# A change to a kernel

A Trainium2 kernel in Tile for eight cores. Each change is traced through the code before it is run; then its result is given, and at the end why.

## The reference

~~~python
import numpy as np
import jax
import jax.numpy as jnp
def _softmax(x, axis=-1):
    return jax.nn.softmax(x, axis=axis)
def _gelu(x):
    return jax.nn.gelu(x, approximate=True)
def _silu(x):
    return jax.nn.silu(x)
def _sigmoid(x):
    return jax.nn.sigmoid(x)
def _layernorm(x, axis=-1, eps=1e-05):
    m = jnp.mean(x, axis=axis, keepdims=True)
    v = jnp.var(x, axis=axis, keepdims=True)
    return (x - m) / jnp.sqrt(v + eps)
def _scatter_add(tgt, idx, src, axis=0):
    return tgt.at[idx].add(src)
def _segment_sum(src, seg, n):
    return jax.ops.segment_sum(src, seg, n)
kernel_name = 'mk_flamingo_gated_d1_seqx_r4_51d8a4'
def setup_float32(seed: int=0):
    np.random.seed(seed)
    _w = jnp.asarray
    def _rec_inputs():
        import jax
        import jax.numpy as jnp
        _rk = jax.random.key(0)
        x = -0.0002928 + 1 * jax.random.normal(jax.random.fold_in(_rk, 1), (16, 256, 256), jnp.float32)
        _lenS = 256 - jax.random.randint(jax.random.fold_in(_rk, 7), (16,), 0, max(1, 256 // 4) + 1, jnp.int32)
        _lenS2 = 256 - jax.random.randint(jax.random.fold_in(_rk, 8), (16,), 0, max(1, 256 // 4) + 1, jnp.int32)
        _ctx_1024P = jax.random.normal(jax.random.fold_in(_rk, 11), (16, 16, 256), jnp.float32)
        _ctx_1024c = jax.random.dirichlet(jax.random.fold_in(_rk, 511), 0.3 * jnp.ones((16,), jnp.float32), (16, 256))
        _ctx_1024t = jnp.einsum('bsk,bkd->bsd', _ctx_1024c, _ctx_1024P)
        _ctx_1024t = _ctx_1024t * jax.lax.rsqrt(jnp.mean(jnp.square(_ctx_1024t)) + 1e-12) * 0.953939
        ctx_1024 = -1.39393e-06 + 0.999914 * (_ctx_1024t + 0.3 * jax.random.normal(jax.random.fold_in(_rk, 611), (16, 256, 256), jnp.float32))
        _g = jax.random.normal(jax.random.fold_in(_rk, 9001), (2, 1), jnp.float32)
        _g = jnp.sign(_g) * jnp.maximum(jnp.abs(_g), 1.0) + (_g == 0) * 1.0
        g_xattn = _g[0]
        g_ffn = _g[1]
        return (x, ctx_1024, g_xattn, g_ffn)
    x, ctx_1024, g_xattn, g_ffn = _rec_inputs()
    def _L0_xattn_setup():
        import jax, jax.numpy as jnp
        import numpy as np
        EMBD = 256
        NUM_HEAD = 16
        HEAD = EMBD // NUM_HEAD
        key = jax.random.key(0)
        ks = jax.random.split(key, 9)
        B, S, D = (2, 512, EMBD)
        s = 1.0 / np.sqrt(D)
        return {'q': jax.random.normal(ks[0], (B, S, D), jnp.float32), 'k': jax.random.normal(ks[1], (B, S, D), jnp.float32), 'v': jax.random.normal(ks[2], (B, S, D), jnp.float32), 'Wq': jax.random.uniform(ks[3], (D, D), jnp.float32, -s, s), 'bq': jax.random.uniform(ks[4], (D,), jnp.float32, -s, s), 'Wk': jax.random.uniform(ks[5], (D, D), jnp.float32, -s, s), 'bk': jax.random.uniform(ks[6], (D,), jnp.float32, -s, s), 'Wv': jax.random.uniform(ks[7], (D, D), jnp.float32, -s, s), 'bv': jax.random.uniform(ks[8], (D,), jnp.float32, -s, s)}
    _L0_xattn_all = _L0_xattn_setup()
    _L0_xattn_in = {k: v for k, v in _L0_xattn_all.items() if k in ('Wq', 'bq', 'Wk', 'bk', 'Wv', 'bv')}
    del _L0_xattn_all
    def _L0_ffn_setup():
        import jax, jax.numpy as jnp
        import numpy as np
        TOP_K = 2
        key = jax.random.key(0)
        k1, k2, k3, k4, k5 = jax.random.split(key, 5)
        B, S, D, F, E = (2, 256, 256, 512, 8)
        return {'x': jax.random.normal(k1, (B, S, D), dtype=jnp.float32), 'router_kernel_DE': jax.random.normal(k2, (D, E), dtype=jnp.float32) * 0.02, 'kernel_gating_EDF': jax.random.normal(k3, (E, D, F), dtype=jnp.float32) * 0.02, 'kernel_up_EDF': jax.random.normal(k4, (E, D, F), dtype=jnp.float32) * 0.02, 'kernel_down_EFD': jax.random.normal(k5, (E, F, D), dtype=jnp.float32) * 0.02}
    _L0_ffn_all = _L0_ffn_setup()
    _L0_ffn_in = {k: v for k, v in _L0_ffn_all.items() if k in ('router_kernel_DE', 'kernel_gating_EDF', 'kernel_up_EDF', 'kernel_down_EFD')}
    del _L0_ffn_all
    return {'x': x, 'ctx_1024': ctx_1024, 'g_xattn': g_xattn, 'g_ffn': g_ffn, 'L0_xattn_Wq': _L0_xattn_in['Wq'], 'L0_xattn_bq': _L0_xattn_in['bq'], 'L0_xattn_Wk': _L0_xattn_in['Wk'], 'L0_xattn_bk': _L0_xattn_in['bk'], 'L0_xattn_Wv': _L0_xattn_in['Wv'], 'L0_xattn_bv': _L0_xattn_in['bv'], 'L0_ffn_router_kernel_DE': _L0_ffn_in['router_kernel_DE'], 'L0_ffn_kernel_gating_EDF': _L0_ffn_in['kernel_gating_EDF'], 'L0_ffn_kernel_up_EDF': _L0_ffn_in['kernel_up_EDF'], 'L0_ffn_kernel_down_EFD': _L0_ffn_in['kernel_down_EFD']}
def reference_float32(x, ctx_1024, g_xattn, g_ffn, L0_xattn_Wq, L0_xattn_bq, L0_xattn_Wk, L0_xattn_bk, L0_xattn_Wv, L0_xattn_bv, L0_ffn_router_kernel_DE, L0_ffn_kernel_gating_EDF, L0_ffn_kernel_up_EDF, L0_ffn_kernel_down_EFD):
    import jax
    import jax.numpy as jnp
    def _L0_xattn_ref(q, k, v, Wq, bq, Wk, bk, Wv, bv):
        import jax, jax.numpy as jnp
        import numpy as np
        EMBD = 256
        NUM_HEAD = 16
        HEAD = EMBD // NUM_HEAD
        B, S, D = q.shape
        H, Hd = (NUM_HEAD, HEAD)
        qp = jnp.einsum('bsd,ed->bse', q, Wq) + bq
        kp = jnp.einsum('bsd,ed->bse', k, Wk) + bk
        vp = jnp.einsum('bsd,ed->bse', v, Wv) + bv
        qp = qp.reshape(B, S, H, Hd).transpose(0, 2, 1, 3)
        kp = kp.reshape(B, S, H, Hd).transpose(0, 2, 1, 3)
        vp = vp.reshape(B, S, H, Hd).transpose(0, 2, 1, 3)
        score = jnp.einsum('bhqd,bhkd->bhqk', qp, kp) / jnp.sqrt(jnp.float32(Hd))
        attn = jax.nn.softmax(score, axis=-1)
        out = jnp.einsum('bhqk,bhkd->bhqd', attn, vp)
        return out.transpose(0, 2, 1, 3).reshape(B, S, H * Hd)
    def _L0_ffn_ref(x, router_kernel_DE, kernel_gating_EDF, kernel_up_EDF, kernel_down_EFD):
        import jax, jax.numpy as jnp
        import numpy as np
        TOP_K = 2
        E = router_kernel_DE.shape[-1]
        x = x.astype(jnp.float32)
        logits_BSE = jnp.einsum('BSD,DE->BSE', x, router_kernel_DE)
        probs_BSE = jax.nn.softmax(logits_BSE.astype(jnp.float32), axis=-1)
        weights_BSK, indices_BSK = jax.lax.top_k(probs_BSE, TOP_K)
        norm_weights_BSK = jax.nn.softmax(weights_BSK, axis=-1)
        one_hot_BSKE = jax.nn.one_hot(indices_BSK, num_classes=E, dtype=x.dtype)
        full_weights_BSE = jnp.sum(one_hot_BSKE * norm_weights_BSK[..., None], axis=2)
        gating_BSEF = jnp.einsum('BSD,EDF->BSEF', x, kernel_gating_EDF)
        act_BSEF = jax.nn.silu(gating_BSEF)
        up_BSEF = jnp.einsum('BSD,EDF->BSEF', x, kernel_up_EDF)
        fuse_BSEF = act_BSEF * up_BSEF
        down_BSED = jnp.einsum('BSEF,EFD->BSED', fuse_BSEF, kernel_down_EFD)
        out_BSD = jnp.einsum('BSED,BSE->BSD', down_BSED, full_weights_BSE)
        return out_BSD.astype(jnp.float32)
    x = x + jnp.tanh(g_xattn[0]) * _L0_xattn_ref(_layernorm(x, axis=-1), ctx_1024, ctx_1024, L0_xattn_Wq, L0_xattn_bq, L0_xattn_Wk, L0_xattn_bk, L0_xattn_Wv, L0_xattn_bv)
    x = x + jnp.tanh(g_ffn[0]) * _L0_ffn_ref(_layernorm(x, axis=-1), L0_ffn_router_kernel_DE, L0_ffn_kernel_gating_EDF, L0_ffn_kernel_up_EDF, L0_ffn_kernel_down_EFD)
    return x
_drawn_inputs = setup_float32
def setup_float32(seed=0):
    import zlib
    import numpy as np
    out = dict(_drawn_inputs(seed))
    spreads = {}
    factors = {'L0_xattn_bq': 8.0,
     'L0_xattn_bk': 8.0,
     'L0_ffn_router_kernel_DE': 4.214,
     'L0_ffn_kernel_gating_EDF': 3.675,
     'L0_ffn_kernel_up_EDF': 3.643,
     'L0_ffn_kernel_down_EFD': 3.638}
    for name, (base, spread) in spreads.items():
        noise = np.random.default_rng([zlib.crc32(name.encode()), seed]).standard_normal(out[name].shape)
        drawn = base * np.exp(spread * noise) if base else spread * noise
        out[name] = jnp.asarray(drawn.astype(out[name].dtype))
    for name, factor in factors.items():
        out[name] = (out[name] * factor).astype(out[name].dtype)
    return out
def setup_inputs():
    return {k: jnp.asarray(v).astype(jnp.bfloat16) for k, v in setup_float32(0).items()}
def reference(**inputs):
    out = reference_float32(**{k: v.astype(jnp.float32) for k, v in inputs.items()})
    return jax.tree.map(lambda v: v.astype(jnp.bfloat16), out)
~~~

## The kernel

This version passes the check below. Parts that the changes do not touch are left out, as marked.

~~~python
import concourse.bass as bass
import concourse.tile as tile
from concourse import mybir
F32 = mybir.dt.float32
BF16 = mybir.dt.bfloat16
AF = mybir.ActivationFunctionType
OP = mybir.AluOpType
AX = mybir.AxisListType
PSUM = bass.MemoryType.PSUM
P = 128
D = 256
H = 16
HD = 16
E = 8
F = 512
C = 128
EPS = 1e-5
def input_shard_spec():
    ax = ("core_a", "core_b", "hbm")
    return {"x": (ax, None, None), "ctx_1024": (ax, None, None)}
def kernel(tc, ins, outs):
    nc = tc.nc
# ... lines 23 to 28 left out
    ET = mybir.EngineType
    with ExitStack() as st:
        const = st.enter_context(tc.tile_pool(name="const", bufs=1))
        wpool = st.enter_context(tc.tile_pool(name="wpool", bufs=1))
        act = st.enter_context(tc.tile_pool(name="act", bufs=1))
        work = st.enter_context(tc.tile_pool(name="work", bufs=2))
        ps_m = st.enter_context(tc.tile_pool(name="ps_m", bufs=2, space=PSUM))
        ps_x = tc.tile_pool(name="ps_x", bufs=1, space=PSUM)
        ps_xp = ps_x.__enter__()
        def ctile(pool, shape, dt, name):
            return pool.tile(shape, dt, name=name, tag=name)
        def wtile(shape, dt, name, bufs=2):
            return work.tile(shape, dt, name=name, tag=name, bufs=bufs)
        def psum_m(shape, dt):
            return ps_m.tile(shape, dt, name="pm", tag="m")
        xbank = [ps_xp.tile([P, 512], F32, name=f"xb{i}", tag=f"xb{i}") for i in range(6)]
# ... lines 45 to 58 left out
        tg = ctile(const, [P, 2], F32, "tg")
        dume = ctile(const, [P, 1], F32, "dume")
        warm = ctile(const, [P, 512], BF16, "warm")
# ... lines 62 to 69 left out
        x1 = ctile(act, [P, 2, 2, D], F32, "x1")
        mine = ctile(act, [P, 2, 2, D], BF16, "mine")
# ... lines 72 to 88 left out
        V, A, T, G = nc.vector, nc.scalar, nc.tensor, nc.gpsimd
        MS = tc.manual_schedule(engines={ET.PE, ET.Activation, ET.DVE, ET.Pool, ET.SP})
        MS.__enter__()
        def ldw(eng, n):
            eng.dma_start(out=w_in[n][:], in_=ins["L0_xattn_" + n].rearrange("(k p) d -> p k d", p=P))
        def ldx(b):
            nc.sync.dma_start(out=xt[:, b], in_=x[b].rearrange("(p j) d -> p j d", j=2))
        def ldc(b):
            nc.sync.dma_start(out=ct[:, b], in_=ctx[b].rearrange("(p j) d -> p j d", j=2))
# ... lines 98 to 126 left out
        for e in range(E):
# ... lines 128 to 135 left out
            wd.append(d_)
        def vcopy(out, in_):
            V.tensor_copy(out=out, in_=in_)
        def acopy(out, in_):
            A.copy(out=out, in_=in_)
        def ln_stats(srcs, tagp):
# ... lines 142 to 153 left out
        def ln_apply(dst, srcs, mv, rs, eng=None):
            for j, s in enumerate(srcs):
                (eng or V).tensor_scalar(out=dst[:, j], in0=s, scalar1=mv[:, j, 0:1], scalar2=rs[:, j:j + 1],
                                op0=OP.subtract, op1=OP.mult)
        def w_transposes(n, dst, ev):
            pt = psum_m([P, 2, D], BF16)
            for dk in range(2):
                for ek in range(2):
                    T.transpose(out=pt[:, dk, ek * P:(ek + 1) * P], in_=w_in[n][:, ek, dk * P:(dk + 1) * P],
                                identity=ident[:])
            ev(out=dst[:], in_=pt[:])
        def xpose(src, b, dst, ev):
            pt = psum_m([P, 2, 2, P], BF16)
            for j in range(2):
                for dk in range(2):
                    T.transpose(out=pt[:, dk, j], in_=src[:, j, dk * P:(dk + 1) * P], identity=ident[:])
            ev(out=dst[:, :, 2 * b:2 * b + 2], in_=pt[:])
        def wq_of(dk, g):
            return wqT[:, dk, g * P:(g + 1) * P]
        def wk_of(dk, g):
            return wkT[:, dk, g * P:(g + 1) * P]
# ... lines 175 to 190 left out
        def qmask(b, vs, g=None, eng=None):
            for v in vs:
                gs = slice(0, 2) if g is None else g
                (eng or V).tensor_scalar(out=qT[:, b, v, gs], in0=qraw[:, b, gs], scalar1=hmask[:, v:v + 1],
                                         scalar2=None, op0=OP.mult)
        def vproj(b):
            pv = psum_m([P, 2, D], F32)
            for j in range(2):
                for dk in range(2):
                    T.matmul(pv[:, j], lhsT=cT[:, dk, 2 * b + j], rhs=wvT[:, dk], start=(dk == 0), stop=(dk == 1))
            o, i_ = va[:, b, :, :, 0:HD], pv[:].rearrange("p j (h i) -> p j h i", h=H)
            if b == 0:
                V.tensor_scalar(out=o, in0=i_, scalar1=tg[:, 0:1], scalar2=None, op0=OP.mult)
            else:
                A.activation(o, i_, AF.Copy, scale=tg[:, 0:1])
        for i in range(5):
            T.matmul(xbank[4][:], lhsT=warm[:, 0:P], rhs=warm[:], start=True, stop=True)
        def xtile(i, bf):
            t = xbank[i]
            return lambda shape, dt: t[:].rearrange("p (g t) -> p g t", g=2)[:, 0:shape[1]]
        mv0, rs0 = ln_stats([xt[:, 0, j] for j in range(2)], "1")
        G.memset(tri[:], 1.0)
# ... lines 213 to 216 left out
        G.memset(ones[:], 1.0)
        G.iota(iotac[:], pattern=[[1, C], [0, E]], base=0, channel_multiplier=0, allow_small_or_imprecise_dtypes=True)
        G.iota(iota8[:], pattern=[[1, E]], base=0, channel_multiplier=0, allow_small_or_imprecise_dtypes=True)
        w_transposes("Wk", wkT, vcopy)
        xpose(ct[:, 0], 0, cT, acopy)
        w_transposes("Wq", wqT, acopy)
        pb = psum_m([P, 4, 2], BF16)
        for g in range(4):
            T.transpose(out=pb[:, g, 0:1], in_=(bqrow, bkrow)[g // 2][:, (g % 2) * P:(g % 2 + 1) * P],
                        identity=ident[0:1, 0:1])
        xn0 = wtile([P, 2, D], BF16, "xn")
        ln_apply(xn0, [xt[:, 0, j] for j in range(2)], mv0, rs0)
        vcopy(out=bqk[:], in_=pb[:, :, 0])
        V.tensor_tensor(out=mb0[:], in0=bqk[:, 0:1], in1=hmask[:, 0:1], op=OP.mult)
        proj(0, kT, wk_of, cT, xtile(2, 0), 0, 2, "aa")
        xpose(xn0, 0, xnT, vcopy)
        w_transposes("Wv", wvT, acopy)
        pq = proj(0, qT, wq_of, xnT, xtile(0, 0), 0, 1, "")
        pr_ = proj(0, qT, wq_of, xnT, xtile(3, 0), 0, 1, "")
        A.activation(qT[:, 0, 0, 0], pq[:, 0], AF.Identity, scale=hmask[:, 0:1], bias=mb0[:, 0:1])
        V.tensor_scalar(out=qT[:, 0, 1, 0], in0=pr_[:, 0], scalar1=bqk[:, 0:1], scalar2=hmask[:, 1:2],
                        op0=OP.add, op1=OP.mult)
        A.activation(qraw[:, 0, 0], pq[:, 0], AF.Identity, bias=bqk[:, 0:1])
        proj(0, qT, wq_of, xnT, xtile(1, 0), 1, 1, "v")
        qmask(0, range(2, 4), 0)
        A.activation(tg[:, 0:1], gt[:, 0:1], AF.Tanh)
        ps_x.__exit__(None, None, None)
        ps_o = st.enter_context(tc.tile_pool(name="ps_o", bufs=1, space=PSUM, reuse_waits="tile"))
        ps_s = tc.tile_pool(name="ps_s", bufs=2, space=PSUM, reuse_waits="tile")
        ps_sp = ps_s.__enter__()
        def psum_s(shape, dt=F32):
            return ps_sp.tile(shape, dt, name="sc", tag="sc")
        def psum_o(i):
            return ps_o.tile([P, 512], F32, name=f"po{i}", tag=f"po{i}")
        mv1 = {}
        po = {}
        def scores(b, hp):
            G_, v2 = divmod(hp, 4)
            sc = psum_s([P, 2, 2, 2 * P])
            for i in range(2):
                for kt in range(2):
                    T.matmul(sc[:, i, kt], lhsT=kT[:, b, G_, kt * P:(kt + 1) * P], rhs=qT[:, b, 2 * v2 + i, G_],
                             start=True, stop=True)
            pr = wtile([P, 2, 2, 2 * P], BF16, "pr", 6)
            A.activation(pr[:], sc[:], AF.Exp, scale=0.25)
            return pr
        def po_view(b, G_):
            if (b, G_) not in po:
                po[b, G_] = psum_o(G_)
            return po[b, G_][:, 0:2 * 8 * (HD + 1)].rearrange("p (j h i) -> p j h i", j=2, h=8)
        def av(b, hp, pr):
            G_, v2 = divmod(hp, 4)
            pov = po_view(b, G_)
            for i in range(2):
                h = 8 * G_ + 2 * v2 + i
                for j in range(2):
                    for kt in range(2):
                        T.matmul(pov[:, j, h % 8], lhsT=pr[:, i, kt, j * P:(j + 1) * P], rhs=va[:, b, kt, h],
                                 start=(kt == 0), stop=(kt == 1))
        def attn_out(b, G_):
            pov = po_view(b, G_)
            rl = wtile([P, 2, 8], F32, "rl")
            V.reciprocal(out=rl[:], in_=pov[:, :, :, HD])
            at = wtile([P, 2, 8, HD], F32, "at")
            V.tensor_tensor(out=at[:], in0=pov[:, :, :, 0:HD],
                            in1=rl[:].unsqueeze(3).to_broadcast([P, 2, 8, HD]), op=OP.mult)
            d0 = 8 * HD * G_
            V.tensor_tensor(out=x1[:, b, :, d0:d0 + 8 * HD], in0=at[:].rearrange("p j h i -> p j (h i)"),
                            in1=xb[:, b, :, d0:d0 + 8 * HD], op=OP.add)
            V.tensor_copy(out=den[:, b, G_], in_=pov[:, :, :, HD])
        def range_check():
            cl = wtile([P, 4 * H], F32, "cl")
            dv = den[:].rearrange("p b g j h -> p (b g j h)")
            V.tensor_scalar(out=cl[:], in0=dv, scalar1=1e-25, scalar2=1e25, op0=OP.max, op1=OP.min)
            V.tensor_tensor(out=cl[:], in0=cl[:], in1=dv, op=OP.is_equal)
            V.tensor_reduce(out=okm[:], in_=cl[:], axis=AX.X, op=OP.min)
        def flags():
            pk = psum_m([P, 1], F32)
            T.matmul(pk[:], lhsT=ones[:], rhs=okm[:], start=True, stop=True)
            f2 = wtile([1, 1], F32, "f2")
            nm = wtile([1, 2], F32, "nm")
            V.tensor_scalar(out=f2[:], in0=pk[0:1, :], scalar1=P - 0.5, scalar2=2.0, op0=OP.is_lt, op1=OP.mult)
            V.tensor_reduce(out=nm[:], in_=nraw[:], axis=AX.X, op=OP.max)
            V.tensor_scalar(out=code[:], in0=nm[:], scalar1=C + 0.5, scalar2=f2[:, 0:1], op0=OP.is_gt, op1=OP.add)
            V.tensor_reduce(out=codef[:], in_=code[:].unsqueeze(1).to_broadcast([1, 16, 2]), axis=AX.X, op=OP.max)
        def share_flags():
            cc.remote_dma_broadcast_einops(codes[:], codef[:], remote_sem=cc.sems[3], repeat="R p f -> S p R f")
        def any_flag():
            cc.wait_inc(cc.sems[3], 16, acquire=[codes[:]])
            V.tensor_reduce(out=gcode[:], in_=codes[:].rearrange("p r f -> p (r f)"), axis=AX.X, op=OP.max)
        def route_steps(b, big):
            R = {}
            def s0():
                ptf = psum_m([P, 2, 2, P], F32)
                for j in range(2):
                    for dk in range(2):
                        T.transpose(out=ptf[:, dk, j], in_=x1[:, b, j, dk * P:(dk + 1) * P], identity=identf[:])
                x1T = wtile([P, 2, 2, P], F32, "x1T")
                big(out=x1T[:], in_=ptf[:])
                R["x1T"] = x1T
                R["mv"], R["rs"] = ln_stats([x1[:, b, j] for j in range(2)], "2")
            def s1():
                pl = psum_m([P, 2, E], F32)
                for j in range(2):
                    for dk in range(2):
                        T.matmul(pl[:, j], lhsT=R["x1T"][:, dk, j], rhs=wrc[:, dk], start=(dk == 0), stop=(dk == 1))
                lg = wtile([P, 2, E], F32, "lg")
                vcopy(out=lg[:], in_=pl[:])
                mx = wtile([P, 2, 8], F32, "mx")
                ix = wtile([P, 2, 8], U32, "ix")
                for j in range(2):
                    V.max(out=mx[:, j], in_=lg[:, j])
                for j in range(2):
                    V.max_index(out=ix[:, j], in_max=mx[:, j], in_values=lg[:, j])
                ixf = wtile([P, 2, 2], F32, "ixf")
                vcopy(out=ixf[:], in_=ix[:, :, 0:2])
                E12 = wtile([P, 2, 2, E], F32, "E12")
                V.tensor_tensor(out=E12[:].rearrange("p j k e -> p (j k) e"),
                                in0=iota8[:].unsqueeze(1).to_broadcast([P, 4, E]),
                                in1=ixf[:].rearrange("p j k -> p (j k)").unsqueeze(2).to_broadcast([P, 4, E]),
                                op=OP.is_equal)
                m2 = wtile([P, 2, E], BF16, "m2")
                V.tensor_tensor(out=m2[:], in0=E12[:, :, 0], in1=E12[:, :, 1], op=OP.add)
                hi = wtile([P, 2, D], BF16, "hi", 4)
                ln_apply(hi, [x1[:, b, j] for j in range(2)], R["mv"], R["rs"], G)
                zz = wtile([P, 2, 8], F32, "zz")
                G.tensor_tensor(out=zz[:], in0=mx[:], in1=mx[:, :, 0:1].to_broadcast([P, 2, 8]), op=OP.subtract)
                G.tensor_tensor(out=zz[:], in0=zz[:], in1=R["rs"][:].unsqueeze(2).to_broadcast([P, 2, 8]), op=OP.mult)
                R.update(m2=m2, E12=E12, hi=hi, zz=zz)
            def s2():
                m2 = R["m2"]
                pp = psum_m([P, 3, E], F32)
                T.matmul(pp[:, 0], lhsT=tri[:], rhs=m2[:, 0], start=True, stop=True)
                T.matmul(pp[:, 1], lhsT=ones[:], rhs=m2[:, 0], start=True, stop=False)
                T.matmul(pp[:, 1], lhsT=tri[:], rhs=m2[:, 1], start=False, stop=True)
                for j in range(2):
                    T.matmul(pp[:, 2], lhsT=ones[:], rhs=m2[:, j], start=(j == 0), stop=(j == 1))
# ... lines 354 to 358 left out
                S = wtile([P, 2, C, E], BF16, "S")
                for j in range(2):
                    V.tensor_tensor(out=S[:, j], in0=iotac[:], in1=pos[:, j].unsqueeze(1).to_broadcast([P, C, E]),
                                    op=OP.is_equal)
                R.update(pos=pos, nn=nn, S=S)
            def s3():
                tz = wtile([P, 2, 8], F32, "tz")
                A.activation(tz[:], R["zz"][:], AF.Tanh, scale=0.5)
                dn = wtile([P, 2, 8], F32, "dn")
                V.tensor_scalar(out=dn[:], in0=tz[:], scalar1=-1.0, scalar2=1.0, op0=OP.mult, op1=OP.add)
                V.reciprocal(out=dn[:], in_=dn[:])
                es = wtile([P, 2, 8], F32, "es")
                V.scalar_tensor_tensor(out=es[:], in0=tz[:], scalar=1.0, in1=dn[:], op0=OP.add, op1=OP.mult)
                p1 = wtile([P, 2], F32, "p1")
                V.tensor_reduce(out=p1[:], in_=es[:], axis=AX.X, op=OP.add)
                V.reciprocal(out=p1[:], in_=p1[:])
                dd = wtile([P, 2], F32, "dd")
                V.scalar_tensor_tensor(out=dd[:], in0=es[:, :, 1], scalar=-1.0, in1=p1[:], op0=OP.add, op1=OP.mult)
                R["dd"] = dd
            def s4():
                th = wtile([P, 2], F32, "th")
                A.activation(th[:], R["dd"][:], AF.Tanh, scale=-0.5)
                w12 = wtile([P, 2, 2], F32, "w12")
                G.tensor_scalar(out=w12[:, :, 0], in0=th[:], scalar1=0.5, scalar2=0.5, op0=OP.mult, op1=OP.add)
                G.tensor_scalar(out=w12[:, :, 1], in0=th[:], scalar1=-0.5, scalar2=0.5, op0=OP.mult, op1=OP.add)
                wa = wtile([P, 2, 2, E], F32, "wa")
                G.tensor_tensor(out=wa[:].rearrange("p j k e -> p (j k) e"),
                                in0=R["E12"][:].rearrange("p j k e -> p (j k) e"),
                                in1=w12[:].rearrange("p j k -> p (j k)").unsqueeze(2).to_broadcast([P, 4, E]),
                                op=OP.mult)
                wt = wtile([P, 2, E], BF16, "wt", 4)
                G.tensor_tensor(out=wt[:], in0=wa[:, :, 0], in1=wa[:, :, 1], op=OP.add)
                R["wt"] = wt
            return R, [s0, s1, s2, s3, s4]
        def gather(R, eg, evs):
            if eg == 0:
                R["xg"] = wtile([P, 2, E, C], BF16, "xg")
            for m in range(2):
                pg = psum_m([P, 4, C], F32)
                for j in range(2):
                    T.matmul(pg[:], lhsT=R["hi"][:, j, m * P:(m + 1) * P],
                             rhs=R["S"][:, j, :, 4 * eg:4 * eg + 4].rearrange("p c e -> p e c"),
                             start=(j == 0), stop=(j == 1))
                evs[m](out=R["xg"][:, m, 4 * eg:4 * eg + 4], in_=pg[:])
        def slot_weights(R):
            pw = psum_m([P, E], F32)
            for e in range(E):
                for j in range(2):
                    T.matmul(pw[:, e:e + 1], lhsT=R["S"][:, j, :, e], rhs=R["wt"][:, j, e:e + 1],
                             start=(j == 0), stop=(j == 1))
            R["wsl"] = wtile([P, E], F32, "wsl")
            vcopy(out=R["wsl"][:], in_=pw[:])
        def scat_t(R, eg, ev):
            if eg == 0:
                R["ST"] = wtile([P, E, 2, P], BF16, "ST")
            pt = psum_m([P, 4, 2, P], BF16)
            for ei in range(4):
                for j in range(2):
                    T.transpose(out=pt[:, ei, j], in_=R["S"][:, j, :, 4 * eg + ei], identity=ident[:])
            ev(out=R["ST"][:, 4 * eg:4 * eg + 4], in_=pt[:])
        def load_counts(b, R):
            _, regs = nc.values_load_multi_w_load_instructions(
                R["nn"][0:1, 0:E], engines=[ET.PE], min_val=1, max_val=C,
                skip_runtime_bounds_check_because="clamped to [1, C] where it is computed")
            sh = [T.shape_register(8 * b + e) for e in range(E)]
            for q in range(2):
                T.move_shape(sh[4 * q:4 * q + 4], [[(1, regs[4 * q + i])] for i in range(4)])
            R["sh"] = sh
        def ffn_in(R, e):
            pgu = fbank[e % 2]
            for gu, w in ((0, wg), (1, wu)):
                for f in range(4):
                    for dk in range(2):
                        o, r = pgu[gu][:, f], R["xg"][:, dk, e]
                        o, r = o.shape_from_register(R["sh"][e]), r.shape_from_register(R["sh"][e])
                        T.matmul(o, lhsT=w[e][:, dk, f * P:(f + 1) * P], rhs=r, start=(dk == 0), stop=(dk == 1))
            sg = wtile([P, 4, C], BF16, "sg", 3)
            A.activation(sg[:], pgu[0][:], AF.Silu)
            hT = wtile([P, 4, C], BF16, "hT", 4)
            V.tensor_tensor(out=hT[:], in0=pgu[1][:], in1=sg[:], op=OP.mult)
            return hT
        def ffn_out(R, e, hT):
            if e == 0:
                R["ys"] = wtile([P, E, D], BF16, "ys")
            py = psum_m([P, D], F32)
            for f in range(4):
                T.matmul(py[:], lhsT=hT[:, f], rhs=wd[e][:, f], start=(f == 0), stop=(f == 3))
            A.activation(R["ys"][:, e], py[:], AF.Copy, scale=R["wsl"][:, e:e + 1])
        def scatter(R, e):
            if e == 0:
                R["pf"] = [psum_o(0), psum_o(1)]
            for j in range(2):
                T.matmul(R["pf"][j][:, 0:D], lhsT=R["ST"][:, e, j], rhs=R["ys"][:, e], start=(e == 0), stop=(e == E - 1))
        def finish(b, R):
            for j in range(2):
                V.scalar_tensor_tensor(out=mine[:, b, j], in0=R["pf"][j][:, 0:D], scalar=tg[:, 1:2], in1=x1[:, b, j],
                                       op0=OP.mult, op1=OP.add)
        def stage_weights(e):
            g_, u_, d_ = wtile([P, 2, F], BF16, "sw_g", 1), wtile([P, 2, F], BF16, "sw_u", 1), wtile([P, 4, D], BF16, "sw_d", 1)
            one = bass.ds(e, 1)
            nc.sync.dma_start(out=g_[:], in_=ins["L0_ffn_kernel_gating_EDF"][one].rearrange("o (k p) f -> p (o k) f", p=P))
            nc.sync.dma_start(out=u_[:], in_=ins["L0_ffn_kernel_up_EDF"][one].rearrange("o (k p) f -> p (o k) f", p=P))
            nc.sync.dma_start(out=d_[:], in_=ins["L0_ffn_kernel_down_EFD"][one].rearrange("o (k p) d -> p (o k) d", p=P))
            return g_, u_, d_
        def swiglu(ws, xin, k):
            pgu = fbank[k]
            for gu in range(2):
                for f in range(4):
                    for dk in range(2):
                        T.matmul(pgu[gu][:, f], lhsT=ws[gu][:, dk, f * P:(f + 1) * P], rhs=xin[:, dk],
                                 start=(dk == 0), stop=(dk == 1))
            sg = wtile([P, 4, C], BF16, "sgr", 1)
            A.activation(sg[:], pgu[0][:], AF.Silu)
            hT = wtile([P, 4, C], BF16, "hTr", 1)
            V.tensor_tensor(out=hT[:], in0=pgu[1][:], in1=sg[:], op=OP.mult)
            py = psum_m([P, D], F32)
            for f in range(4):
                T.matmul(py[:], lhsT=hT[:, f], rhs=ws[2][:, f], start=(f == 0), stop=(f == 3))
            return py
        def overflow(b, R):
            mxn = wtile([1, 8], F32, "mxn")
            mxi = wtile([1, 8], U32, "mxi")
            V.max(out=mxn[:], in_=nraw[:, b])
            V.max_index(out=mxi[:], in_max=mxn[:], in_values=nraw[:, b])
            ni = wtile([1, 8], I32, "ni")
            V.tensor_copy(out=ni[:], in_=mxn[:])
            ei = wtile([1, 8], I32, "ei")
            V.tensor_copy(out=ei[:], in_=mxi[:])
            for k in range(3):
                n = nc.values_load(ni[0:1, k:k + 1], min_val=0, max_val=2 * P,
                                   skip_runtime_bounds_check_because="counts of 256 tokens")
                with tc.If(n > C):
                    e = nc.values_load(ei[0:1, k:k + 1], min_val=0, max_val=E - 1,
                                       skip_runtime_bounds_check_because="index of one of E values")
                    ws = stage_weights(e)
                    pc = wtile([P, 2], F32, "pc")
                    wc = wtile([P, 2], BF16, "wc")
                    V.tensor_scalar(out=pc[:], in0=R["pos"][:, :, bass.ds(e, 1)].rearrange("p j o -> p (j o)"),
                                    scalar1=-float(C), scalar2=None, op0=OP.add)
                    V.tensor_copy(out=wc[:], in_=R["wt"][:, :, bass.ds(e, 1)].rearrange("p j o -> p (j o)"))
                    S2 = wtile([P, 2, C], BF16, "S2")
                    ST2 = wtile([P, 2, P], BF16, "ST2")
                    xg2 = wtile([P, 2, C], BF16, "xg2")
                    for j in range(2):
                        V.tensor_scalar(out=S2[:, j], in0=iotac[:, :, 0], scalar1=pc[:, j:j + 1], scalar2=None,
                                        op0=OP.is_equal)
                    pg = psum_m([P, 2, C], F32)
                    for m in range(2):
                        for j in range(2):
                            T.matmul(pg[:, m], lhsT=R["hi"][:, j, m * P:(m + 1) * P], rhs=S2[:, j],
                                     start=(j == 0), stop=(j == 1))
                    acopy(out=xg2[:], in_=pg[:])
                    pw = psum_m([P, 1], F32)
                    for j in range(2):
                        T.matmul(pw[:], lhsT=S2[:, j], rhs=wc[:, j:j + 1], start=(j == 0), stop=(j == 1))
                    ws2 = wtile([P, 1], F32, "ws2")
                    vcopy(out=ws2[:], in_=pw[:])
                    pt = psum_m([P, 2, P], BF16)
                    for j in range(2):
                        T.transpose(out=pt[:, j], in_=S2[:, j], identity=ident[:])
                    vcopy(out=ST2[:], in_=pt[:])
                    py = swiglu(ws, xg2, 0)
                    ys2 = wtile([P, D], BF16, "ys2")
                    A.activation(ys2[:], py[:], AF.Copy, scale=ws2[:, 0:1])
                    pa = psum_m([P, 2, D], F32)
                    for j in range(2):
                        T.matmul(pa[:, j], lhsT=ST2[:, j], rhs=ys2[:], start=True, stop=True)
                    for j in range(2):
                        V.scalar_tensor_tensor(out=mine[:, b, j], in0=pa[:, j], scalar=tg[:, 1:2], in1=mine[:, b, j],
                                               op0=OP.mult, op1=OP.add)
        def safe_attention():
            qv, kv = qT[:].rearrange("p b v g t -> p (b v g) t"), kT[:].rearrange("p b g t -> p (b g) t")
            vv = va[:].rearrange("p b kt h i -> p kt b h i")
            with tc.For_i(0, 2, 1) as b:
                with tc.For_i(0, 8, 1) as v:
                    for G_ in range(2):
                        qc, kc = wtile([P, 2 * P], BF16, "qc"), wtile([P, 2 * P], BF16, "kc")
                        vcopy(out=qc[:], in_=qv[:, bass.ds(b * 16 + v * 2 + G_, 1)].rearrange("p o t -> p (o t)"))
                        vcopy(out=kc[:], in_=kv[:, bass.ds(b * 2 + G_, 1)].rearrange("p o t -> p (o t)"))
                        hd = v + 8 * G_
                        for j in range(2):
                            ps = psum_m([P, 2 * P], F32)
                            T.matmul(ps[:], lhsT=qc[:, j * P:(j + 1) * P], rhs=kc[:], start=True, stop=True)
                            nm = wtile([P, 1], F32, "rnm")
                            V.tensor_reduce(out=nm[:], in_=ps[:], axis=AX.X, op=OP.max)
                            V.tensor_scalar(out=nm[:], in0=nm[:], scalar1=-0.25, scalar2=None, op0=OP.mult)
                            ex = wtile([P, 2, P], BF16, "rex")
                            A.activation(ex[:], ps[:].rearrange("p (k t) -> p k t", k=2), AF.Exp, scale=0.25,
                                         bias=nm[:, 0:1])
                            pt = psum_m([P, 2, P], BF16)
                            for kt in range(2):
                                T.transpose(out=pt[:, kt], in_=ex[:, kt], identity=ident[:])
                            pT = wtile([P, 2, P], BF16, "rpT")
                            vcopy(out=pT[:], in_=pt[:])
                            pv = psum_m([P, HD + 1], F32)
                            for kt in range(2):
                                T.matmul(pv[:], lhsT=pT[:, kt],
# ... lines 556 to 590 left out
        def load_code(at):
            return nc.values_load(at, min_val=0, max_val=3,
                                  skip_runtime_bounds_check_because="a sum of 2 * (0 or 1) and 0 or 1")
        def rare(b, R):
            cv = load_code(code[0:1, b:b + 1])
            with tc.If(cv > 0):
                with tc.If(cv < 2) as cmp:
                    overflow(b, R)
                with cmp.Else():
                    if b == 0:
                        safe_attention()
                    dense_experts(b)
# ... lines 603 to 610 left out
        def send(b, parts, cc, sems, enter):
            for arm in tc.SwitchCoreId(engines=[ET.Pool, ET.SP], n=128):
                rank = arm.logical % 8
                base = arm.logical - rank
                if rank:
                    info = get_peer_info(arm.pa, pa_of[base])
                    for sem, js in zip(sems, parts):
                        cc.remote_dma(every[:, b, rank, js], mine[:, b, js],
                                      remote_sem=sem, pid=info.peer_pid, routing_id=info.peer_routing_id,
                                      dma_engine_mask=info.peer_dma_mask)
                else:
                    if enter:
                        cc.wait_entry_barrier(synchronizes=[])
                    nc.sync.dma_start(out=ov[b][:, 0], in_=mine[:, b])
                    total = sum(bin(get_peer_info(pa_of[base + r], arm.pa).peer_dma_mask).count("1")
                                for r in range(1, 8))
# ... lines 627 to 629 left out
        def b1_stats():
            mv1["s"] = ln_stats([xt[:, 1, j] for j in range(2)], "1")
        def b1_xn():
            mv1["xn"] = wtile([P, 2, D], BF16, "xn")
            ln_apply(mv1["xn"], [xt[:, 1, j] for j in range(2)], *mv1["s"])
        def xb_prep():
            G.tensor_scalar(out=tbv[:], in0=bvb[:], scalar1=tg[:, 0:1], scalar2=None, op0=OP.mult)
            for b in range(2):
                for j in range(2):
                    G.tensor_tensor(out=xb[:, b, j], in0=xt[:, b, j], in1=tbv[:], op=OP.add)
            G.tensor_copy(out=wrf[:], in_=wr[:])
        def router_centre():
            pwm = psum_m([P, E], F32)
            for dk in range(2):
                T.matmul(pwm[:], lhsT=onesf[:], rhs=wrf[:, dk], start=(dk == 0), stop=(dk == 1))
            V.tensor_tensor(out=wrc[:], in0=wrf[:], in1=pwm[:].unsqueeze(1).to_broadcast([P, 2, E]), op=OP.subtract)
        R0, r0 = route_steps(0, vcopy)
        R1, r1 = route_steps(1, acopy)
        def p1(dst, w_of, src, engs):
            return lambda: proj(1, dst, w_of, src, psum_m, 0, 2, engs)
        def dummy(b, G_, n=1):
            def f():
                for _ in range(n):
                    po_view(b, G_)
                    T.matmul(po[b, G_][:, 272:512], lhsT=warm[:, 0:P], rhs=warm[:, 0:240], start=True, stop=True)
            return f
        fill = {
            0: [lambda: qmask(0, range(4, 8), 0), lambda: qmask(0, range(4, 8), 1, G), lambda: vproj(0), b1_stats],
            1: [lambda: xpose(ct[:, 1], 1, cT, acopy), xb_prep, lambda: qmask(0, range(0, 2), 1), b1_xn,
                lambda: qmask(0, range(2, 4), 1)],
            3: [lambda: xpose(mv1["xn"], 1, xnT, vcopy)],
            4: [p1(kT, wk_of, cT, "av"), dummy(0, 0, 1)],
            5: [p1(qT, wq_of, xnT, "aa"), lambda: attn_out(0, 0)],
            6: [lambda: vproj(1), lambda: qmask(1, range(4, 8), 1, G), lambda: qmask(1, range(0, 4))],
            7: [lambda: qmask(1, range(4, 8), 0), router_centre],
            8: [lambda: attn_out(0, 1), dummy(1, 0, 1)],
            9: [dummy(1, 0, 1)],
            10: [r0[0]],
            11: [r0[1]],
            12: [dummy(1, 0, 2)],
            13: [r0[2], lambda: attn_out(1, 0)],
            14: [lambda: load_counts(0, R0)],
            15: [lambda: gather(R0, 0, (vcopy, acopy)), r0[3]],
        }
        avs = {2: (0, 1), 3: (2,), 4: (3,), 5: (4,), 6: (5,), 7: (6,), 8: (7,), 9: (8,), 10: (9,), 11: (10,), 12: (11,), 13: (12,), 14: (13,)}
        prs = {}
        N = 16
        prs[0] = scores(0, 0)
        for p in range(N):
            if p + 1 < N:
                prs[p + 1] = scores((p + 1) // 8, (p + 1) % 8)
            for q in avs.get(p, ()):
                av(q // 8, q % 8, prs.pop(q))
            for f in fill.get(p, ()):
                f()
        av(1, 6, prs.pop(14))
        av(1, 7, prs.pop(15))
        A.activation(dume[:], dume[:], AF.Silu)
        r0[4]()
        attn_out(1, 1)
        ps_s.__exit__(None, None, None)
        ps_f = st.enter_context(tc.tile_pool(name="ps_f", bufs=1, space=PSUM, reuse_waits="tile"))
        fbank = [[ps_f.tile([P, 4, C], F32, name=f"f{i}{k}", tag=f"f{i}{k}") for k in range(2)] for i in range(2)]
        for fb in fbank:
            for f_ in fb:
                T.matmul(f_[:], lhsT=warm[:, 0:P], rhs=warm[:], start=True, stop=True)
        A.activation(tg[:, 1:2], gt[:, 1:2], AF.Tanh)
        RR = (R0, R1)
        mfill = {
            0: [lambda: gather(R0, 1, (vcopy, acopy))],
            1: [lambda: scat_t(R0, 0, vcopy), lambda: slot_weights(R0)],
            2: [r1[0], range_check],
            3: [r1[1], lambda: scat_t(R0, 1, acopy)],
            4: [r1[2]],
            5: [flags],
            6: [lambda: load_counts(1, R1), lambda: gather(R1, 0, (acopy, vcopy)), r1[3]],
            7: [lambda: gather(R1, 1, (acopy, vcopy)), r1[4]],
            8: [lambda: slot_weights(R1), lambda: scat_t(R1, 0, vcopy)],
            9: [lambda: scat_t(R1, 1, acopy)],
        }
        sfill = {11: (), 12: (8, 9)}
        hs = {}
        for s in range(2 * E + 3):
            if s == 6:
                cm = tc.collective(replica_groups=[list(range(8))], shared_outs=[every[:], codes[:]], sems=4)
                cc = cm.__enter__()
                share_flags()
            if s == 12:
                any_flag()
            if s == 15:
                gv = load_code(gcode[0:1, 0:1])
            if s < 2 * E:
                hs[s] = ffn_in(RR[s // E], s % E)
            for f in mfill.get(s, ()):
                f()
            if 0 <= s - 2 < 2 * E:
                ffn_out(RR[(s - 2) // E], (s - 2) % E, hs.pop(s - 2))
            for q in sfill.get(s, (s - 3,) if s >= 3 else ()):
                scatter(RR[q // E], q % E)
                if q == E - 1:
                    finish(0, R0)
                    MS.__exit__(None, None, None)
                    send(0, [slice(0, 2)], cc, cc.sems[0:1], True)
                    MS = tc.manual_schedule(engines={ET.PE, ET.Activation, ET.DVE, ET.Pool, ET.SP})
                    MS.__enter__()
        finish(1, R1)
        MS.__exit__(None, None, None)
        send(1, [slice(0, 1), slice(1, 2)], cc, cc.sems[1:3], True)
        cm.__exit__(None, None, None)
        with tc.If(gv > 0, preferred_fallthrough_block=False):
            rare(0, R0)
            rare(1, R1)
            with tc.collective(replica_groups=[list(range(8))], shared_outs=[every[:]], sems=2) as cc:
                for b in range(2):
                    send(b, [slice(0, 2)], cc, cc.sems[b:b + 1], b == 0)
~~~

## The check

Each version is built for the chip and then run in the instruction-level simulator with its race detector on. The run must end, and the outputs must be finite and agree with the reference within bounds. A version can fail by a data race, a semaphore race, a deadlock, NaN or inf, wrong values, a read of memory that it has not written, or a refusal by the build. The simulator fills memory that was never written with NaN and refuses most reads of bytes that still belong to an earlier tile. Tile gives a tile its slot at its first write; tiles of one tag take their slots in the order in which the code first writes them, while other ready work may be reordered; a deadlock over slots is found when the kernel is built.

## Change 1, to the kernel above

~~~diff
--- before.py
+++ after.py
@@ -305,7 +305,7 @@
             cc.wait_inc(cc.sems[3], 16, acquire=[codes[:]])
             V.tensor_reduce(out=gcode[:], in_=codes[:].rearrange("p r f -> p (r f)"), axis=AX.X, op=OP.max)
         def route_steps(b, big):
-            R = {}
+            R = {"b": b}
             def s0():
                 ptf = psum_m([P, 2, 2, P], F32)
                 for j in range(2):
@@ -400,14 +400,9 @@
                              rhs=R["S"][:, j, :, 4 * eg:4 * eg + 4].rearrange("p c e -> p e c"),
                              start=(j == 0), stop=(j == 1))
                 evs[m](out=R["xg"][:, m, 4 * eg:4 * eg + 4], in_=pg[:])
-        def slot_weights(R):
-            pw = psum_m([P, E], F32)
-            for e in range(E):
-                for j in range(2):
-                    T.matmul(pw[:, e:e + 1], lhsT=R["S"][:, j, :, e], rhs=R["wt"][:, j, e:e + 1],
-                             start=(j == 0), stop=(j == 1))
-            R["wsl"] = wtile([P, E], F32, "wsl")
-            vcopy(out=R["wsl"][:], in_=pw[:])
+        def weigh(R, j):
+            V.tensor_tensor(out=R["S"][:, j], in0=R["S"][:, j],
+                            in1=R["wt"][:, j].unsqueeze(1).to_broadcast([P, C, E]), op=OP.mult)
         def scat_t(R, eg, ev):
             if eg == 0:
                 R["ST"] = wtile([P, E, 2, P], BF16, "ST")
@@ -423,7 +418,10 @@
             sh = [T.shape_register(8 * b + e) for e in range(E)]
             for q in range(2):
                 T.move_shape(sh[4 * q:4 * q + 4], [[(1, regs[4 * q + i])] for i in range(4)])
-            R["sh"] = sh
+            sg = [T.shape_register(16 + e) for e in range(E)]
+            for q in range(2):
+                T.move_shape(sg[4 * q:4 * q + 4], [[(E, regs[4 * q + i])] for i in range(4)])
+            R["sh"], R["sg"] = sh, sg
         def ffn_in(R, e):
             pgu = fbank[e % 2]
             for gu, w in ((0, wg), (1, wu)):
@@ -443,15 +441,16 @@
             py = psum_m([P, D], F32)
             for f in range(4):
                 T.matmul(py[:], lhsT=hT[:, f], rhs=wd[e][:, f], start=(f == 0), stop=(f == 3))
-            A.activation(R["ys"][:, e], py[:], AF.Copy, scale=R["wsl"][:, e:e + 1])
+            A.copy(out=R["ys"][:, e], in_=py[:])
         def scatter(R, e):
             if e == 0:
-                R["pf"] = [psum_o(0), psum_o(1)]
+                R["pf"] = psum_o(R["b"])
             for j in range(2):
-                T.matmul(R["pf"][j][:, 0:D], lhsT=R["ST"][:, e, j], rhs=R["ys"][:, e], start=(e == 0), stop=(e == E - 1))
+                T.matmul(R["pf"][:, j * D:(j + 1) * D], lhsT=R["ST"][:, e, j], rhs=R["ys"][:, e],
+                         start=(e == 0 and j == 0), stop=(e == E - 1), skip_group_check=True)
         def finish(b, R):
             for j in range(2):
-                V.scalar_tensor_tensor(out=mine[:, b, j], in0=R["pf"][j][:, 0:D], scalar=tg[:, 1:2], in1=x1[:, b, j],
+                V.scalar_tensor_tensor(out=mine[:, b, j], in0=R["pf"][:, j * D:(j + 1) * D], scalar=tg[:, 1:2], in1=x1[:, b, j],
                                        op0=OP.mult, op1=OP.add)
         def stage_weights(e):
             g_, u_, d_ = wtile([P, 2, F], BF16, "sw_g", 1), wtile([P, 2, F], BF16, "sw_u", 1), wtile([P, 4, D], BF16, "sw_d", 1)
@@ -697,17 +696,16 @@
         RR = (R0, R1)
         mfill = {
             0: [lambda: gather(R0, 1, (vcopy, acopy))],
-            1: [lambda: scat_t(R0, 0, vcopy), lambda: slot_weights(R0)],
+            1: [lambda: weigh(R0, 0), lambda: weigh(R0, 1), lambda: scat_t(R0, 0, vcopy)],
             2: [r1[0], range_check],
             3: [r1[1], lambda: scat_t(R0, 1, acopy)],
             4: [r1[2]],
             5: [flags],
             6: [lambda: load_counts(1, R1), lambda: gather(R1, 0, (acopy, vcopy)), r1[3]],
             7: [lambda: gather(R1, 1, (acopy, vcopy)), r1[4]],
-            8: [lambda: slot_weights(R1), lambda: scat_t(R1, 0, vcopy)],
+            8: [lambda: weigh(R1, 0), lambda: weigh(R1, 1), lambda: scat_t(R1, 0, vcopy)],
             9: [lambda: scat_t(R1, 1, acopy)],
         }
-        sfill = {11: (), 12: (8, 9)}
         hs = {}
         for s in range(2 * E + 3):
             if s == 6:
@@ -724,7 +722,7 @@
                 f()
             if 0 <= s - 2 < 2 * E:
                 ffn_out(RR[(s - 2) // E], (s - 2) % E, hs.pop(s - 2))
-            for q in sfill.get(s, (s - 3,) if s >= 3 else ()):
+            for q in ((s - 3,) if s >= 3 else ()):
                 scatter(RR[q // E], q % E)
                 if q == E - 1:
                     finish(0, R0)
~~~

### Trace

1. Hunks in order.
 - `R = {"b": b}`: the route dictionary carries its batch index.
 - `slot_weights` goes (one `ps_m` tile, tag `wsl`). `weigh` multiplies `R["S"][:, j]` ([P, 128, 8] BF16) in place by `wt`.
 - `load_counts`: eight more shape registers, 16 to 23, with step `E`.
 - `ffn_out`: evacuation without a scale.
 - `scatter`: one bank, `psum_o(R["b"])`, halves of 256 columns, a single `start`.
 - `finish`: reads those halves.
 - `mfill` 1 and 8: `weigh` twice ahead of `scat_t`. `sfill` is dropped, so scatter runs at `s - 3` throughout.

2. Arithmetic. Earlier, slot c of expert e was scaled by wsl[c,e], the sum over tokens of S·wt, and then spread by S transposed. Now the token row carries S·wt, and `ys` is unscaled. A slot holds at most one token, since `pos` is the rank that `iotac` is compared with, so both forms give wt·y for that token. S is 0 or 1 and `wt` is already BF16, so the product is exact. What changes is where `ys` is rounded to BF16, which stays an ordinary BF16 rounding.

3. Does any reader of S need the unweighted form after `weigh`? `gather(R0, 0, ...)` is at p = 15 and `gather(R0, 1, ...)` at s = 0; `weigh(R0, ...)` is at s = 1. For R1 the gathers are at s = 6 and 7, `weigh` at s = 8. Then `scat_t(R0, 0)` at s = 1, `scat_t(R0, 1)` at s = 3, and R1's at s = 8 and 9 want the weighted form. `overflow` builds its own `S2` from `R["pos"]`. Tag `S` has two buffers, one for each batch. The PE-read to DVE-write and DVE-write to PE-read edges are tile dependencies on S, which Tile orders.

4. Is `wt` there before `weigh`? `r0[4]()` runs after the attention loop; `r1[4]` is at s = 7. Each ends with `R["wt"] = wt` after the Pool write. Tag `wt` has four buffers and two uses in these steps. The operand `R["wt"][:, j]` is [P, 8], broadcast to [P, C, E] with a zero step over C, in SBUF. Input and output are the same address pattern, so no element is written ahead of the read of another. Both inputs start on partition 0, so the quadrant hazard of the Trainium skill's Vector engine page does not apply.

5. Slots past an expert's count. `ffn_in` writes only `sh[e]` columns of `pgu`, yet `AF.Silu` and the multiply read all 128. Before, those `ys` rows were multiplied by wsl = 0; now they stay nonzero and meet zero rows of `ST`. Can 0·NaN arise? The four `fbank` tiles are filled wholly by `T.matmul(f_[:], lhsT=warm[:, 0:P], rhs=warm[:], ...)`, and later leftovers are earlier experts' finite sums. The old `py` times 0 needed finite values just as much, and BF16 keeps the fp32 exponent range. Rows past the count contribute 0. The filling of `warm` is in lines left out.

6. The shared bank. At s = 3, e = 0: j = 0 has `start=(e == 0 and j == 0)`, True, on columns 0 to 255. By the Trainium skill's PSUM page, that clears the bits of the whole 2 KiB bank over the written quadrants, and sets those of columns 0 to 255. Then j = 1 has start False on columns 256 to 511, where bits are clear: it overwrites rather than adds. For e = 1 to 7 both halves add. At e = 7 `stop` changes no data. The same page names this idiom, first flag on the first matmul only and groups on disjoint columns. Can j = 1 overtake j = 0? The TensorE page has MATMULs start and complete in program order, and PE is in the manual schedule, so the code's order is kept. 2·256 fp32 = 2048 bytes is exactly the bank and the [P, 512] tile.

7. Would the simulator object to an accumulating write with no opening of its own columns, over bytes of po(1,0)? `skip_group_check=True` names that check. The simulator follows written bits, and j = 0's flag cleared them, so j = 1 does not read the old tile's data. The tile's first write is j = 0, so the slot is taken before j = 1. This closes by the bits; it remains the newest kind of access.

8. Slots of `po0` and `po1`, one buffer each. R0 takes po0: its last tile, po(1,0), ends with `attn_out(1, 0)` at p = 13. R1 takes po1: po(1,1) ends with `attn_out(1, 1)` before the FFN. The dropped `sfill` kept scatter(8) at s = 12 because R1 reused both banks of R0. Now s = 11 runs scatter(8) in po1, while `finish(0, R0)` from s = 10 reads po0. PE and DVE sit in different banks, so no collision follows there.

9. Run of the scatter loop. s = 3 gives q = 0; s = 10 gives q = 7 and `finish(0, R0)`; s = 11 gives q = 8; s = 18 gives q = 15, the last trip of range(19). Each needs `ys`: `ffn_out` of 0 is at s = 2, of 8 at s = 10, of 15 at s = 17, always a trip earlier. `ST` experts 4 to 7: `scat_t(R0, 1)` at s = 3 precedes q = 4 at s = 7; R1's at s = 9 precedes q = 12 at s = 15.

10. Could the new DVE work close a cycle at s = 1? PE: `ffn_in(1)`, then `scat_t`, which waits for `weigh`. DVE: `hT` of expert 1, `weigh` (needs Pool's `wt` and the s = 0 gathers, both earlier), then the copy. Nothing there waits on a later PE instruction. `ps_m` loses one tile per batch, and each remaining tile has its evacuation right after it.

11. `A.copy(out=R["ys"][:, e], in_=py[:])` reads fp32 PSUM and writes BF16 SBUF, legal on ScalarE. `finish` takes one PSUM input and one SBUF input on DVE, also legal. `wsl` has no printed reader left.

12. Registers 16 to 23. `sg` gets `(E, regs[...])`, and R["sg"] is never read; `ffn_in` still takes R["sh"], registers 0 to 15, and its local `sg` is the Silu tile. Batch 1 rewrites 16 to 23 on the same engine with no reader between. A wrong step there cannot reach data. The Trainium skill does not say how many shape registers there are; a refusal over an index or a repeated handle is possible but nothing printed indicates it.

13. Weighing: no ordering, slot or arithmetic fault follows. The riskiest new access is the start=False matmul of j = 1 at e = 0, closed by `start=(e == 0 and j == 0)` with PE order. What remains open is the capacity behind `T.shape_register(16 + e)` and the hidden body of `dense_experts`. The forecast is a pass, with a build refusal as the main alternative.

Verdict before the run: it passes the check (chance of passing: 79 in 100).

### Result

The version passed the check.

## Why change 1 passed

A near version gave wrong values:

~~~text
AssertionError: relative error 2.481719e-01 > 2e-2
assert 0.24817185970882383 < 0.02
~~~

From that version to this one (the hunks that bear on the fault; 2 others are left out):

~~~diff
--- before.py
+++ after.py
@@ -400,19 +401,4 @@
                              start=(j == 0), stop=(j == 1))
                 evs[m](out=R["xg"][:, m, 4 * eg:4 * eg + 4], in_=pg[:])
-        gb = []
-        def open_g():
-            gb.append(psum_o(1))
-            T.matmul(gb[0][:], lhsT=warm[:, 0:P], rhs=warm[:], start=True, stop=True)
-        def gather_n(R, eg, m, ev):
-            if "xg" not in R:
-                R["xg"] = wtile([P, 2, E, C], BF16, "xg")
-            pg = gb[0][:].rearrange("p (e c) -> p e c", e=4)
-            for ei in range(4):
-                e = 4 * eg + ei
-                for j in range(2):
-                    T.matmul(pg[:, ei].shape_from_register(R["sh"][e]), lhsT=R["hi"][:, j, m * P:(m + 1) * P],
-                             rhs=R["S"][:, j, :, e].shape_from_register(R["sg"][e]),
-                             start=(j == 0), stop=(j == 1))
-            ev(out=R["xg"][:, m, 4 * eg:4 * eg + 4], in_=pg)
         def weigh(R, j):
             V.tensor_tensor(out=R["S"][:, j], in0=R["S"][:, j],
@@ -710,15 +696,15 @@
         RR = (R0, R1)
         mfill = {
-            1: [open_g, lambda: weigh(R0, 0), lambda: weigh(R0, 1), lambda: scat_t(R0, 0, vcopy)],
-            2: [lambda: gather_n(R0, 1, 0, acopy), r1[0], range_check],
-            3: [lambda: gather_n(R0, 1, 1, acopy), r1[1], lambda: scat_t(R0, 1, acopy)],
+            0: [lambda: gather(R0, 1, (vcopy, acopy))],
+            1: [lambda: weigh(R0, 0), lambda: weigh(R0, 1), lambda: scat_t(R0, 0, vcopy)],
+            2: [r1[0], range_check],
+            3: [r1[1], lambda: scat_t(R0, 1, acopy)],
             4: [r1[2]],
             5: [flags],
-            6: [lambda: load_counts(1, R1), lambda: gather_n(R1, 0, 0, acopy), r1[3]],
-            7: [lambda: gather_n(R1, 1, 0, acopy), r1[4]],
+            6: [lambda: load_counts(1, R1), lambda: gather(R1, 0, (acopy, vcopy)), r1[3]],
+            7: [lambda: gather(R1, 1, (acopy, vcopy)), r1[4]],
             8: [lambda: weigh(R1, 0), lambda: weigh(R1, 1), lambda: scat_t(R1, 0, vcopy)],
             9: [lambda: scat_t(R1, 1, acopy)],
         }
-        mpost = {6: [lambda: gather_n(R1, 0, 1, vcopy)], 7: [lambda: gather_n(R1, 1, 1, vcopy)]}
         hs = {}
         for s in range(2 * E + 3):
~~~

The in-place `weigh` is the weak spot: it multiplies `R["S"][:, j]` by `wt`, while `gather` needs the 0/1 `S` so that `xg` holds unscaled rows of `hi`. The line that keeps it right is `0: [lambda: gather(R0, 1, (vcopy, acopy))]`, one trip ahead of `1: [lambda: weigh(R0, 0), lambda: weigh(R0, 1), ...]`. Batch 1 gathers at trips 6 and 7 and weighs at 8. The rule is Tile's: it orders dependent accesses to `S` in the order in which the code writes them, so a gather written after `weigh` reads weighted values.

The near version weighs batch 0 at trip 1 and runs `gather_n(R0, 1, 0, acopy)` and `gather_n(R0, 1, 1, acopy)` at trips 2 and 3. Experts 4 to 7 of batch 0 then receive wt·x. The SwiGLU is not linear, and the weighted `ST` applies wt once more at the output. All values stay finite and no access races, which fits `relative error 2.481719e-01 > 2e-2`. The message gives only a total error and does not name the experts. Batch 1 of the near version gathers at 6 and 7, before its `weigh` at 8, so this fault is absent there. The register-shaped reads of `gather_n` were not run separately.

On a chip. No chip run of this version is shown, and a pass in the simulator leaves that open.

The trace in hindsight. The forecast was right. Step 3 decided it: `gather(R0, 1, ...)` at s = 0, `weigh(R0, ...)` at s = 1, batch 1 at 6, 7 and 8, which recounts correctly and is exactly the order that the near version breaks. Step 13 calls the start=False matmul the riskiest access; the printed hunks of the near version's diff leave that matmul alone. The pass settles, for the build and the simulator, the doubts about registers 16 to 23 (step 12) and the group check (step 7). Step 2 rested on the left-out computation of `pos`, step 5 on the left-out filling of `warm`, and step 13 left the body of `dense_experts` open.

To carry over. When a change scales a one-hot selection tile in place, list every reader of that tile in issue order and check that each one needing the unscaled values is written before the scaling, for each batch separately.
